# A change to a kernel

A Trainium2 kernel in Tile. Each change is traced through the code before it is run; then its result is given, and at the end why.

## The inputs

The reference program's inputs, by name, type and shape:

~~~text
L0_attn_x: float32 [1, 2048, 512]
L0_attn_ln1_g: float32 [512]
L0_attn_ln1_b: float32 [512]
L0_attn_ln2_g: float32 [512]
L0_attn_ln2_b: float32 [512]
L0_attn_tm_g: float32 [512]
L0_attn_tm_b: float32 [512]
L0_attn_time_decay: float32 [512]
L0_attn_time_first: float32 [512]
L0_attn_Wk: float32 [512, 512]
L0_attn_Wv: float32 [512, 512]
L0_attn_Wr: float32 [512, 512]
L0_attn_Wo: float32 [512, 512]
L0_attn_bo: float32 [512]
L0_attn_cm_g: float32 [512]
L0_attn_cm_b: float32 [512]
L0_attn_Wck: float32 [512, 2048]
L0_attn_Wcv: float32 [2048, 512]
L0_attn_Wcr: float32 [512, 512]
L0_ffn_gate_w: float32 [512, 32]
L0_ffn_e_bias: float32 [32]
L0_ffn_Wu: float32 [32, 512, 256]
L0_ffn_Wd: float32 [32, 256, 512]
L0_ffn_Wsu: float32 [512, 1024]
L0_ffn_Wsd: float32 [1024, 512]
~~~

## The kernel

This version passes the check below. Parts that the changes do not touch are left out, as marked.

~~~python
from contextlib import ExitStack, nullcontext
import concourse.bass as bass
import concourse.tile as tile
from concourse import mybir
from concourse._compat import with_exitstack
from concourse.masks import make_identity
F32 = mybir.dt.float32
F32R = mybir.dt.float32r
F16 = mybir.dt.float16
I32 = mybir.dt.int32
U32 = mybir.dt.uint32
AF = mybir.ActivationFunctionType
ALU = mybir.AluOpType
AX = mybir.AxisListType
PSUM = bass.MemoryType.PSUM
DRAM = bass.MemoryType.DRAM
P = 128
T = 2048
H = 512
NT = T // P
NG = T // 512
HC = H // P
NE = 32
NI = 256
TOPK = 4
NP_MAX = (T * TOPK - NE * (P + 1)) // (2 * P) + NE
NS_MAX = NE
NP_STATIC = 27
NS_STATIC = 27
NB = 2 * NP_MAX + NS_MAX
N_NEAR = 2
EXP_ZERO = -110.0
def run(gen):
    for _ in gen:
        pass
def chain(*gens):
    for gen in gens:
        yield from gen
def weave(main, n_main, side, n_side):
    done = 0
    for k, _ in enumerate(main):
        while done < (k + 1) * n_side / n_main:
            if next(side, "end") == "end":
# ... lines 44 to 49 stand in the diff
    const = ctx.enter_context(tc.tile_pool(name="const", bufs=1))
    dram = ctx.enter_context(tc.tile_pool(name="dram", bufs=1, space=DRAM))
    ps = ctx.enter_context(tc.tile_pool(name="ps", bufs=4, space=PSUM))
    apool = ctx.enter_context(tc.tile_pool(name="apool", bufs=1))
    def wk(name):
        return ps.tile([P, 512], F32, tag="wk", name=name)
    def acc(name):
        return ps.tile([P, 512], F32, tag="acc", name=name)
    def mm3(o, lhs, rhs, start, stop):
        nc.tensor.matmul(o, lhs[0], rhs[0], start=start, stop=False)
        nc.tensor.matmul(o, lhs[0], rhs[1], start=False, stop=False)
        nc.tensor.matmul(o, lhs[1], rhs[0], start=False, stop=stop)
    def lo_of(o, x, hi):
        nc.vector.tensor_tensor(o, x, hi.bitcast(F32), ALU.subtract)
    ident = const.tile([P, P], F32, name="ident")
    make_identity(nc, ident)
    ones = const.tile([P, P], F32, name="ones")
    nc.gpsimd.memset(ones, 1.0)
    mhalf = const.tile([P, 4], F32, name="mhalf")
    nc.gpsimd.memset(mhalf, -0.5)
    dist_i = const.tile([P, NT], I32, name="dist_i")
    nc.gpsimd.iota(dist_i, pattern=[[-P, NT]], base=T - 1, channel_multiplier=-1)
    dist = const.tile([P, NT], F32, name="dist")
    nc.vector.tensor_copy(dist, dist_i)
    def column(name, src):
        t = const.tile([P, HC], F32, name=name)
        with nc.allow_non_contiguous_dma(reason="a vector by partition"):
            nc.scalar.dma_start(t, src.rearrange("(c p) -> p c", p=P))
        return t
    def row(pool, name, src, n=H):
# ... lines 80 to 82 left out
    h_d = dram.tile([T, H], F32, name="h_d")
    y_d = dram.tile([NB * P, H], F32, name="y_d")
    A = [apool.tile([P, H], F32, name=f"A{i}") for i in range(NT)]
    rs0 = const.tile([P, NT], F32, name="rs0")
    nb0 = const.tile([P, NT], F32, name="nb0")
    def rstd(pool, var, eps, name):
        n = var.shape[1]
        ve = pool.tile([P, n], F32, tag="ve", name=f"ve_{name}")
        nc.vector.tensor_scalar_add(ve, var, eps)
        r = pool.tile([P, n], F32, tag="rstd", name=f"rstd_{name}")
        nc.gpsimd.tensor_tensor(r, ve, mhalf[:, :n], ALU.pow)
        return r
    def neg_mul(o, m, r):
        nc.vector.scalar_tensor_tensor(o, m, -1.0, r, ALU.mult, ALU.mult)
    def stats(pool, mv, x):
        st = pool.tile([P, 6], F32, tag="st", name="st")
        nc.vector.bn_stats(st, x)
        nc.vector.bn_aggr(mv, st)
    rt = ctx.enter_context(tc.tile_pool(name="rt", bufs=1))
    oh = [rt.tile([P, 4, TOPK, NE], F16, name=f"oh{g}") for g in range(NG)]
    wj = [rt.tile([P, 4, TOPK], F32, name=f"wj{g}") for g in range(NG)]
    mask = rt.tile([P, NT, NE], F16, name="mask")
    slot_i = rt.tile([P, NT * TOPK], I32, name="slot_i")
# ... lines 106 to 122 stand in the diff
                yield
        mean, var = mv[:, :n, 0], mv[:, :n, 1]
        r = rstd(sm, var, 1e-5, f"a{key}")
        if save is not None:
            nc.vector.tensor_copy(rs0[:, save], r)
            neg_mul(nb0[:, save], mean, r)
        v1 = sm.tile([P, n], F32, tag="v1", name=f"v1_{key}")
        nc.vector.tensor_tensor(v1, var, r, ALU.mult)
        nc.vector.tensor_tensor(v1, v1, r, ALU.mult)
        r1 = rstd(sm, v1, 1e-12, f"b{key}")
# ... lines 133 to 141 stand in the diff
            n2s.append(x1)
            yield
        r2 = rstd(sm, mv2[:, :n, 1], 1e-12, f"c{key}")
        nb2 = sm.tile([P, n], F32, tag="nb2", name=f"nb2_{key}")
        neg_mul(nb2, mv2[:, :n, 0], r2)
        for t in range(n):
            nc.scalar.activation(
# ... lines 149 to 184 stand in the diff
        EB = row(w2, "EB", a["ffn_e_bias"], NE)
        cg = column("cg", a["attn_cm_g"])
# ... lines 187 to 236 stand in the diff
        def prep_a(g, xts):
            n2s = []
            yield from ln_steps(xts, n2s, g, slice(4 * g, 4 * g + 4))
            mix = []
            for c in range(HC):
                pt = wk(f"ptm{g}_{c}")
                for t in range(4):
                    nc.tensor.transpose(
                        pt[:, t * P : (t + 1) * P], n2s[t][:, c * P : (c + 1) * P], ident)
                cs = slice(c, c + 1)
                u = p2.tile([P, 513], F32, tag="tsc", name=f"u{g}_{c}", bufs=3)
                nc.scalar.activation(u[:, 1:512], pt[:, 0:511], AF.Identity, bias=b2[:, cs], scale=k1[:, cs])
                if g == 0:
                    nc.gpsimd.tensor_copy(u[:, 0:1], k0[:, cs])
                else:
                    nc.scalar.activation(u[:, 0:1], prevn[c], AF.Identity, bias=b2[:, cs], scale=k1[:, cs])
                last = const.tile([P, 1], F32, tag=f"lastn{c}", name=f"lastn{g}_{c}", bufs=2)
                nc.scalar.copy(last, pt[:, 511:512])
                prevn[c] = last
                nc.vector.scalar_tensor_tensor(u[:, 0:512], pt, k2[:, cs], u[:, 0:512], ALU.mult, ALU.add)
                mix.append(split(u[:, 0:512], f"m{g}_{c}"))
                yield
            for t in range(4):
                s = slice(t * P, (t + 1) * P)
                pr = wk(f"pr{g}_{t}")
                for c in range(HC):
                    mm3(pr, (mix[c][0][:, s], mix[c][1][:, s]), (wr[0][:, c, :], wr[1][:, c, :]),
                        c == 0, c == HC - 1)
# ... lines 265 to 271 stand in the diff
                xt = load_x(i)
                h0 = p2.tile([P, 513], F32, tag="tsc", name=f"h0_{i}", bufs=3)[:, :H]
                nc.scalar.activation(h0, xt, AF.Identity, bias=nb0[:, i : i + 1], scale=rs0[:, i : i + 1])
                nc.vector.tensor_tensor(A[i], A[i], W2, ALU.mult)
                x2 = p2.tile([P, H], F32, tag="nat", name=f"x2_{i}", bufs=8)
                nc.vector.tensor_tensor(x2, A[i], h0, ALU.add)
                stats(sm, mv[:, t, :], x2)
                nc.gpsimd.tensor_tensor(A[i], x2, xt, ALU.add)
# ... lines 280 to 286 stand in the diff
                nc.vector.scalar_tensor_tensor(x3, x3, r3[:, t : t + 1], B3, ALU.mult, ALU.add)
                stats(sm, mv4[:, t, :], x3)
                yield
            r4 = rstd(sm, mv4[:, :, 1], 1e-12, f"e{g}")
            nb4 = sm.tile([P, 4], F32, tag="nb4", name=f"nb4_{g}")
            neg_mul(nb4, mv4[:, :, 0], r4)
            for t in range(4):
                nc.scalar.activation(x3s[t], x3s[t], AF.Identity,
                                     bias=nb4[:, t : t + 1], scale=r4[:, t : t + 1])
            yield
            xc = []
            for c in range(HC):
                pt = wk(f"ptc{g}_{c}")
# ... lines 300 to 302 left out
                x = p2.tile([P, 513], F32, tag="tsc", name=f"xcf{g}_{c}", bufs=3)
                nc.scalar.activation(
                    x[:, 1:513], pt, AF.Identity, bias=cb[:, c : c + 1], scale=cg[:, c : c + 1])
                last = const.tile([P, 1], F32, tag=f"lastc{c}", name=f"lastc{g}_{c}", bufs=2)
                nc.gpsimd.tensor_copy(last, x[:, 512:513])
                if g == 0:
                    nc.gpsimd.memset(x[:, 0:1], 0.0)
                else:
                    nc.gpsimd.tensor_copy(x[:, 0:1], prevc[c])
                prevc[c] = last
                xc.append(split(x, f"c{g}_{c}"))
# ... lines 314 to 363 stand in the diff
                    raw[:, 0, :].rearrange("p (c n) -> p c n", c=HC),
                    w_up[:, s].rearrange("(c p) n -> p c n", p=P))
            if ic >= 0:
                nc.sync.dma_start(raw[:, 1, :], w_down[ic * P : (ic + 1) * P, :])
            u = slice(0 if ic + 1 < n_ic else 1, 2 if ic >= 0 else 1)
            nc.scalar.copy(hi[:, u, :], raw[:, u, :])
            lo_of(lo[:, u, :], raw[:, u, :], hi[:, u, :])
            ws[ic] = hi, lo
        def up(ic):
            hi, lo = ws[ic - 1]
            pk = wk(f"{name}pk{ic}")
            for c in range(HC):
# ... lines 376 to 387 stand in the diff
            hi, lo = ws.pop(ic)
            kh, kl = ks.pop(ic)
            for t in range(4):
                q = slice(t * P, (t + 1) * P)
                mm3(accs[t], (kh[:, q], kl[:, q]), (hi[:, 1, :], lo[:, 1, :]), ic == 0, ic == n_ic - 1)
        load(-1)
        load(0)
        up(0)
        for ic in range(n_ic):
            if ic + 1 < n_ic:
                up(ic + 1)
# ... lines 399 to 405 stand in the diff
                            compare_op=ALU.is_gt, fill=0.0)
    iota_e = w2.tile([P, NE], F32, name="iota_e")
    ie_i = w2.tile([P, NE], I32, name="ie_i")
    nc.gpsimd.iota(ie_i, pattern=[[1, NE]], base=0, channel_multiplier=0)
    nc.vector.tensor_copy(iota_e, ie_i)
    def cmix(g):
        xc = xcs.pop(g)
        rcs = []
        for t in range(4):
            s = slice(1 + t * P, 1 + (t + 1) * P)
            pr = wk(f"prc{g}_{t}")
            for c in range(HC):
                mm3(pr, (xc[c][0][:, s], xc[c][1][:, s]), (wcr[0][:, c, :], wcr[1][:, c, :]),
                    c == 0, c == HC - 1)
            rc = p2.tile([P, H], F32, tag="rc", name=f"rc{g}_{t}", bufs=4)
            nc.scalar.activation(rc, pr, AF.Sigmoid)
            rcs.append(rc)
# ... lines 423 to 436 stand in the diff
        nb5 = sm.tile([P, 4], F32, tag="nb5", name=f"nb5_{g}")
        neg_mul(nb5, mv[:, :, 0], r5)
        yield
        hs = []
        for t in range(4):
            i = 4 * g + t
            h = p2.tile([P, H], F32, tag="nat", name=f"hn{i}", bufs=8)
# ... lines 444 to 448 left out
        for c in range(HC):
            pt = wk(f"ptg{g}_{c}")
            for t in range(4):
                nc.tensor.transpose(pt[:, t * P : (t + 1) * P], hs[t][:, c * P : (c + 1) * P], ident)
            hT = p2.tile([P, 513], F32, tag="tsc", name=f"hT{g}_{c}", bufs=3)
# ... lines 454 to 456 left out
        lg = p2.tile([P, 513], F32, tag="tsc", name=f"lg{g}", bufs=3)[:NE, :H]
# ... lines 458 to 510 left out
        pr = p2.tile([P, H], F32, tag="nat", name=f"rpr{g}", bufs=8).rearrange("p (t j e) -> p t j e", t=4, j=TOPK)
# ... lines 512 to 515 left out
        V.tensor_reduce(sw, wj[g], AX.X, ALU.add)
        V.tensor_scalar(sw, sw, 1e-20, None, ALU.add)
        V.reciprocal(sw, sw)
        V.tensor_scalar(sw, sw, 2.5, None, ALU.mult)
        V.tensor_tensor(wj[g], wj[g], sw.unsqueeze(2).to_broadcast([P, 4, TOPK]), ALU.mult)
        with nc.allow_low_precision(reason="zeros and ones"):
            V.tensor_reduce(mask[:, 4 * g : 4 * g + 4, :], oht.rearrange("p t j e -> p t e j"), AX.X, ALU.add)
# ... lines 523 to 558 stand in the diff
    nc.gpsimd.affine_select(before, before, pattern=[[1, P]], base=0, channel_multiplier=-1,
                            compare_op=ALU.is_gt, fill=0.0)
    ones16 = rp.tile([P, P], F16, name="ones16")
    nc.gpsimd.memset(ones16, 1.0)
    tmp_i = rp.tile([P, P], I32, name="tmp_i")
    iota_q = rp.tile([P, P], F16, name="iota_q")
    nc.gpsimd.iota(tmp_i, pattern=[[1, P]], base=0, channel_multiplier=0)
    nc.vector.tensor_copy(iota_q, tmp_i)
    tok_ii = rp.tile([P, NT], I32, name="tok_ii")
    nc.gpsimd.iota(tok_ii, pattern=[[P, NT]], base=0, channel_multiplier=1)
    tokf = rp.tile([P, NT], F32, name="tokf")
    nc.vector.tensor_copy(tokf, tok_ii)
    k_i = rp.tile([P, NT], I32, name="k_i")
    nc.gpsimd.iota(k_i, pattern=[[P, NT]], base=0, channel_multiplier=0)
    kf = rp.tile([P, NT], F32, name="kf")
# ... lines 574 to 592 stand in the diff
        nps = rp.tile([P, 2, NE], F32, name="nps")
        V.tensor_reduce(nps[:, 1, :], ge, AX.X, ALU.add)
        V.tensor_reduce(nps[:, 0, :], ge.rearrange("p e (k o) -> p e k o", o=2)[:, :, :, 1], AX.X, ALU.add)
        V.scalar_tensor_tensor(nps[:, 1, :], nps[:, 0, :], -2.0, nps[:, 1, :], ALU.mult, ALU.add)
        V.tensor_scalar(nps[:, 1, :], nps[:, 1, :], 0.0, None, ALU.max)
        yield
        ends = rp.tile([P, 2, NE], F32, name="ends")
# ... lines 600 to 616 left out
        lim = rp.tile([P, NE], F32, name="lim")
        V.tensor_scalar(lim, nps[:, 0, :], 2.0 * P, None, ALU.mult)
        st = rp.tile([P, 2, NE], F32, name="start")
        V.tensor_tensor(st, ends, nps, ALU.subtract)
        V.tensor_scalar(st[:, 0, :], st[:, 0, :], 2.0 * P, None, ALU.mult)
        V.tensor_scalar(st[:, 1, :], st[:, 1, :], float(P), float(2 * NP_MAX * P), ALU.mult, ALU.add)
        V.tensor_tensor(st[:, 1, :], st[:, 1, :], st[:, 0, :], ALU.subtract)
        V.tensor_tensor(st[:, 1, :], st[:, 1, :], lim, ALU.subtract)
# ... lines 625 to 679 stand in the diff
    def gather_x(pool, b):
        xg = pool.tile([P, H], F32, tag="xg", name=f"xg{b}", bufs=4)
        nc.gpsimd.indirect_dma_start(
            out=xg, out_offset=None, in_=h_d[:, :],
            in_offset=bass.IndirectOffsetOnAxis(ap=tok_i[:, b : b + 1], axis=0))
        return xg.rearrange("p (k c) -> p c k", c=4)
    def expert_weights(pool, col, key):
# ... lines 687 to 692 left out
    def split_w(pool, w, perm, key):
        h = pool.tile([P, 2 * H], F32R, tag="ewh", name=f"ewh{key}", bufs=4)
        l = pool.tile([P, 2 * H], F32R, tag="ewl", name=f"ewl{key}", bufs=4)
        hv, lv = perm(h), perm(l)
        nc.scalar.copy(hv, w)
        lo_of(lv, w, hv)
        return h, l
    def relu2(pool, pu, n, key):
# ... lines 701 to 709 stand in the diff
        py = wk(f"py{b}")
        for s in range(2):
            qs = slice(q[s], q[s] + P)
            ws = slice(s * H, (s + 1) * H)
            mm3(py, (k[0][:, qs], k[1][:, qs]), (wd[0][:, ws], wd[1][:, ws]), s == 0, s == 1)
# ... lines 715 to 717 left out
    def pair(pool, p):
        key = f"p{p}"
        wu, wd = expert_weights(pool, p, key)
        xv = [gather_x(pool, 2 * p + u) for u in range(2)]
# ... lines 722 to 725 left out
        xh = pool.tile([P, 2 * H], F32R, tag="exh", name=f"exh{key}")
        xl = pool.tile([P, 2 * H], F32R, tag="exl", name=f"exl{key}")
# ... lines 728 to 749 left out
    def single(pool, n):
        key = f"s{n}"
        b = 2 * NP_MAX + n
        wu, wd = expert_weights(pool, P + n, key)
        xv = gather_x(pool, b)
        yield
        wds = split_w(pool, wd.rearrange("p s n -> p (s n)"), lambda w: w, f"d{key}")
# ... lines 757 to 763 stand in the diff
        uv = wu.rearrange("p c (i s) -> p c s i", s=2)
        for s in range(2):
            for c in range(4):
                nc.tensor.matmul(pu[:, s * P : (s + 1) * P], uv[:, c, s, :], xT[:, c * P : (c + 1) * P],
                                 start=c == 0, stop=c == 3)
        k = relu2(pool, pu, 2 * P, key)
# ... lines 770 to 785 stand in the diff
            if n < NP_STATIC:
# ... lines 787 to 807 stand in the diff
                nc.vector.scalar_tensor_tensor(
                    A[i], yg, wj[g][:, t, j : j + 1], A[i], ALU.mult, ALU.add)
# ... lines 810 to 820 stand in the diff
_NAMES = [
    "attn_x", "attn_ln1_g", "attn_ln1_b", "attn_ln2_g", "attn_ln2_b", "attn_tm_g", "attn_tm_b",
    "attn_time_decay", "attn_time_first", "attn_Wv", "attn_Wr", "attn_Wo", "attn_bo", "attn_cm_g",
    "attn_cm_b", "attn_Wck", "attn_Wcv", "attn_Wcr", "ffn_gate_w", "ffn_e_bias", "ffn_Wu", "ffn_Wd",
    "ffn_Wsu", "ffn_Wsd",
# ... lines 826 to 841 left out
~~~

## The check

Each version is built for the chip and then run in the instruction-level simulator with its race detector on. The run must end, and the outputs must be finite and agree with the reference within bounds. A version can fail by a data race, a semaphore race, a deadlock, NaN or inf, wrong values, a read of memory that it has not written, or a refusal by the build. The simulator fills memory that was never written with NaN and refuses most reads of bytes that still belong to an earlier tile. Tile gives a tile its slot at its first write; tiles of one tag take their slots in the order in which the code first writes them, while other ready work may be reordered; a deadlock over slots is found when the kernel is built. The race detector takes semaphore waits and drains, with what follows from them, as order. Queue order serves between TensorE's matmuls and transposes, except in the row-tile case below; on another engine it does not order a compute instruction's write after an earlier compute instruction's read, whatever the distance. It also counts as data races, when nothing orders them, two engines on one PSUM bank and 32-partition quadrant, reads included; two matmuls from different row tiles of one tiling mode into one bank and quadrant; and two Pool instructions in which different Q7 cores both read or both write the same 16 partitions, the cores being counted from each operand's start partition. A wait on an engine's compute instruction covers its earlier compute instructions. Most reads of SBUF or PSUM bytes last written under another tensor's name are refused, padding included.

## Change 1, to the kernel above

~~~diff
--- before.py
+++ after.py
@@ -44,6 +44,13 @@
                 break
             done += 1
     run(side)
+def place(main, side, plan):
+    for n in plan:
+        for _ in range(n):
+            next(side, None)
+        next(main, None)
+    run(side)
+PLAN = (2, 0, 1, 5, 0, 3, 4, 4, 1, 1, 1)
 @with_exitstack
 def fused_kernel(ctx, tc, a, out):
     nc = tc.nc
@@ -106,17 +113,19 @@
     tok_i = rt.tile([P, NB], I32, name="tok_i")
     eb_i = rt.tile([1, 2 * P], I32, name="eb_i")
     over_i = rt.tile([1, 1], I32, name="over_i")
+    ff = ctx.enter_context(tc.tile_pool(name="ff", bufs=2))
     p2ctx = ctx.enter_context(ExitStack())
     w2 = p2ctx.enter_context(tc.tile_pool(name="w2", bufs=1))
     p2 = p2ctx.enter_context(tc.tile_pool(name="p2", bufs=2))
-    sm = p2ctx.enter_context(tc.tile_pool(name="sm", bufs=2))
+    sm = sm_ = p2ctx.enter_context(tc.tile_pool(name="sm", bufs=2))
     def load_x(i, tag="xt", bufs=5):
         xt = p2.tile([P, H], F32, tag=tag, name=f"{tag}{i}", bufs=bufs)
         nc.sync.dma_start(xt, a["attn_x"][0, i * P : (i + 1) * P, :])
         return xt
-    def ln_steps(xts, n2s, key, save=None):
+    def ln_steps(xts, n2s, key, save=None, sm=None, nat=("nat", 8)):
         n = len(xts)
-        mv = sm.tile([P, 4, 2], F32, tag="mv", name=f"mv0_{key}")
+        sm = sm or sm_
+        mv = sm.tile([P, 4, 2], F32, tag="mv", name=f"mv0_{key}", bufs=4)
         for t in range(n):
             stats(sm, mv[:, t, :], xts[t])
             if t % 2:
@@ -133,9 +142,9 @@
         s1 = sm.tile([P, n], F32, tag="s1", name=f"s1_{key}")
         nc.vector.tensor_tensor(s1, r, r1, ALU.mult)
         yield
-        mv2 = sm.tile([P, 4, 2], F32, tag="mv", name=f"mv1_{key}")
+        mv2 = sm.tile([P, 4, 2], F32, tag="mv", name=f"mv1_{key}", bufs=4)
         for t in range(n):
-            x1 = p2.tile([P, H], F32, tag="nat", name=f"x1_{key}_{t}", bufs=8)
+            x1 = p2.tile([P, H], F32, tag=nat[0], name=f"x1_{key}_{t}", bufs=nat[1])
             nc.vector.scalar_tensor_tensor(x1, xts[t], mv[:, t, 0:1], G1, ALU.subtract, ALU.mult)
             nc.vector.scalar_tensor_tensor(x1, x1, s1[:, t : t + 1], B1, ALU.mult, ALU.add)
             stats(sm, mv2[:, t, :], x1)
@@ -149,36 +158,104 @@
                 n2s[t], n2s[t], AF.Identity, bias=nb2[:, t : t + 1], scale=r2[:, t : t + 1])
         yield
     def split(src, key):
-        h = p2.tile([P, 513], F32R, tag="xh", name=f"xh{key}", bufs=8)
-        nc.scalar.copy(h[:, : src.shape[1]], src)
-        l = p2.tile([P, 513], F32R, tag="xl", name=f"xl{key}", bufs=8)
-        lo_of(l[:, : src.shape[1]], src, h[:, : src.shape[1]])
+        n = src.shape[1]
+        h = ff.tile([P, 513], F32R, tag="xh", name=f"xh{key}", bufs=8)
+        nc.scalar.copy(h[:, :n], src)
+        l = ff.tile([P, 513], F32R, tag="xl", name=f"xl{key}", bufs=8)
+        lo_of(l[:, :n], src, h[:, :n])
         return h, l
     with ExitStack() as w1ctx:
         w1 = w1ctx.enter_context(tc.tile_pool(name="w1", bufs=1))
+        smf = w1ctx.enter_context(tc.tile_pool(name="smf", bufs=1))
         td1 = w1.tile([1, H], F32, name="td1")
         nc.sync.dma_start(td1, a["attn_time_decay"].rearrange("(o h) -> o h", o=1))
-        xnear = []
-        for i in range(NT - N_NEAR, NT):
-            xnear.append(w1.tile([P, H], F32, name=f"xnear{i}"))
-            nc.sync.dma_start(xnear[-1], a["attn_x"][0, i * P : (i + 1) * P, :])
-        x0s = [load_x(i) for i in range(4)]
+        xnear = [load_x(i) for i in range(NT - 2, NT)]
         G1 = row(w2, "G1", a["attn_ln1_g"])
         B1 = row(w2, "B1", a["attn_ln1_b"])
+        wv_raw = []
+        for u in range(2):
+            wv_raw.append(ff.tile([P, 2, H], F32, tag="fraw", name=f"wv_raw{u}"))
+            nc.sync.dma_start(
+                wv_raw[u], a["attn_Wv"][2 * u * P : 2 * (u + 1) * P, :].rearrange("(c p) n -> p c n", p=P))
         TD = row(w1, "TD", a["attn_time_decay"])
         g2 = column("g2", a["attn_tm_g"])
         b2 = column("b2", a["attn_tm_b"])
         tf = column("tf", a["attn_time_first"])
-        wg = w1.tile([P, HC, H], F32, name="wg")
-        nc.sync.dma_start(wg, a["attn_Wv"].rearrange("(c p) n -> p c n", p=P))
+        x0s = [load_x(i) for i in range(3)]
         def split_w(name, src):
             hi, lo = [w2.tile([P, HC, H], F32R, name=f"{name}_{x}") for x in ("hi", "lo")]
             for c in range(HC):
                 raw = p2.tile([P, H], F32, tag="nat", name=f"{name}raw{c}", bufs=8)
                 nc.sync.dma_start(raw, src[c * P : (c + 1) * P, :])
                 nc.scalar.copy(hi[:, c, :], raw)
-                lo_of(lo[:, c, :], raw, hi[:, c, :])
+                nc.gpsimd.tensor_tensor(lo[:, c, :], raw, hi[:, c, :].bitcast(F32), ALU.subtract)
             return hi, lo
+        k0 = const.tile([P, HC], F32, name="k0")
+        k1 = const.tile([P, HC], F32, name="k1")
+        k2 = const.tile([P, HC], F32, name="k2")
+        nc.vector.tensor_tensor(k0, tf, b2, ALU.mult)
+        nc.vector.tensor_scalar(k1, tf, -1.0, 1.0, ALU.mult, ALU.add)
+        nc.vector.tensor_tensor(k1, k1, g2, ALU.mult)
+        nc.vector.tensor_tensor(k2, tf, g2, ALU.mult)
+        tdmax = w1.tile([1, 1], F32, name="tdmax")
+        nc.vector.reduce_max(tdmax, td1, axis=AX.X)
+        far = w1.tile([1, 1], I32, name="far")
+        nc.vector.tensor_scalar(far, tdmax, EXP_ZERO / (N_NEAR * P), None, ALU.is_ge)
+        vm = const.tile([P, HC], F32, name="vm")
+        nc.gpsimd.memset(vm, 0.0)
+        wv = []
+        for u in range(2):
+            hi = ff.tile([P, 2, H], F32R, tag="fhi", name=f"wv_hi{u}")
+            nc.scalar.copy(hi, wv_raw[u])
+            lo = ff.tile([P, 2, H], F32R, tag="flo", name=f"wv_lo{u}")
+            for c in range(2):
+                nc.gpsimd.tensor_tensor(lo[:, c, :], wv_raw[u][:, c, :], hi[:, c, :].bitcast(F32), ALU.subtract)
+            wv.append((hi, lo))
+        def decayed(n2s, i0, decs):
+            for u in range(2):
+                nc.scalar.activation(decs[u], TD, AF.Exp, scale=dist[:, i0 + u : i0 + u + 1])
+            xs = []
+            for b in range(2):
+                pt = wk(f"ptv{i0}_{b}")
+                x = p2.tile([P, 513], F32, tag="tsc", name=f"xv{i0}_{b}", bufs=3)
+                for c in range(2):
+                    for u in range(2):
+                        o = c * 2 * P + u * P
+                        nc.tensor.transpose(pt[:, o : o + P], n2s[u][:, (2 * b + c) * P : (2 * b + c + 1) * P], ident)
+                    k = 2 * b + c
+                    o = slice(c * 2 * P, (c + 1) * 2 * P)
+                    nc.scalar.activation(x[:, o], pt[:, o], AF.Identity, bias=b2[:, k : k + 1], scale=g2[:, k : k + 1])
+                xs.append(split(x[:, 0:512], f"v{i0}_{b}"))
+            for u in range(2):
+                pv = acc(f"v{i0 + u}")
+                for c in range(HC):
+                    o = slice(c % 2 * 2 * P + u * P, c % 2 * 2 * P + (u + 1) * P)
+                    mm3(pv, [x[:, o] for x in xs[c // 2]], [w[:, c % 2, :] for w in wv[c // 2]], c == 0, c == HC - 1)
+                nc.vector.tensor_tensor(decs[u], pv, decs[u], ALU.mult)
+            ps_ = wk(f"vsum{i0}")
+            for hc in range(HC):
+                for u in range(2):
+                    nc.tensor.matmul(ps_[:, hc : hc + 1], decs[u][:, hc * P : (hc + 1) * P], ones[:, 0:1],
+                                     start=u == 0, stop=u == 1)
+            nc.vector.tensor_tensor(vm, vm, ps_[:, :HC], ALU.add)
+        n2s = []
+        near_ln = ln_steps(xnear, n2s, "near")
+        next(near_ln)
+        far_v = nc.values_load(far, min_val=0, max_val=1)
+        with tc.If(far_v > 0):
+            for i in range(0, NT - N_NEAR, 2):
+                n2f, xf, decs = [], [], []
+                for u in range(2):
+                    xf.append(ff.tile([P, H], F32, tag="fkh", name=f"xf{i + u}"))
+                    nc.sync.dma_start(xf[u], a["attn_x"][0, (i + u) * P : (i + u + 1) * P, :])
+                    decs.append(ff.tile([P, H], F32, tag="fkl", name=f"decf{i + u}"))
+                run(ln_steps(xf, n2f, f"f{i}", sm=smf, nat=("rc", 4)))
+                decayed(n2f, i, decs)
+        run(near_ln)
+        wr = split_w("wr", a["attn_Wr"])
+        x0s.append(load_x(3))
+        decayed(n2s, NT - N_NEAR,
+                [p2.tile([P, H], F32, tag="nat", name=f"decn{u}", bufs=8) for u in range(2)])
         BO = row(w1, "BO", a["attn_bo"])
         G3 = row(w2, "G3", a["attn_ln2_g"])
         B3 = row(w2, "B3", a["attn_ln2_b"])
@@ -187,50 +264,6 @@
         cb = column("cb", a["attn_cm_b"])
         gw = w2.tile([P, HC, NE], F32, name="gw")
         nc.scalar.dma_start(gw, a["ffn_gate_w"].rearrange("(c p) e -> p c e", p=P))
-        Dacc = w1.tile([P, H], F32, name="Dacc")
-        nc.gpsimd.memset(Dacc, 0.0)
-        Ms = w1.tile([P, HC, H], F32, name="Ms")
-        nc.gpsimd.memset(Ms, 0.0)
-        k0 = const.tile([P, HC], F32, name="k0")
-        k1 = const.tile([P, HC], F32, name="k1")
-        k2 = const.tile([P, HC], F32, name="k2")
-        nc.vector.tensor_tensor(k0, tf, b2, ALU.mult)
-        nc.vector.tensor_scalar(k1, tf, -1.0, 1.0, ALU.mult, ALU.add)
-        nc.vector.tensor_tensor(k1, k1, g2, ALU.mult)
-        nc.vector.tensor_tensor(k2, tf, g2, ALU.mult)
-        def decayed(M, n2, i, start, stop):
-            d = p2.tile([P, H], F32, tag="nat", name=f"dec{i}", bufs=8)
-            nc.scalar.activation(d, TD, AF.Exp, scale=dist[:, i : i + 1])
-            nc.vector.tensor_tensor(Dacc, Dacc, d, ALU.add)
-            dh, dl = split(d, f"d{i}")
-            nh, nl = split(n2, f"n{i}")
-            for c in range(HC):
-                s = slice(c * P, (c + 1) * P)
-                mm3(M[c], (nh[:, s], nl[:, s]), (dh[:, :H], dl[:, :H]), start, stop)
-        tdmax = w1.tile([1, 1], F32, name="tdmax")
-        nc.vector.reduce_max(tdmax, td1, axis=AX.X)
-        far = w1.tile([1, 1], I32, name="far")
-        nc.vector.tensor_scalar(far, tdmax, EXP_ZERO / (N_NEAR * P), None, ALU.is_ge)
-        far_v = nc.values_load(far, min_val=0, max_val=1)
-        with tc.If(far_v > 0):
-            M2 = [acc(f"M2_{c}") for c in range(HC)]
-            n_far = NT - N_NEAR
-            for i in range(0, n_far, 2):
-                xf = []
-                for k in (i, i + 1):
-                    xf.append(load_x(k, "nat", 8))
-                n2s = []
-                run(ln_steps(xf, n2s, f"f{i}"))
-                for k in (0, 1):
-                    decayed(M2, n2s[k], i + k, i + k == 0, i + k == n_far - 1)
-            for c in range(HC):
-                nc.vector.tensor_tensor(Ms[:, c, :], Ms[:, c, :], M2[c], ALU.add)
-        n2s = []
-        run(ln_steps(xnear, n2s, "near"))
-        M = [acc(f"M{c}") for c in range(HC)]
-        for k in range(N_NEAR):
-            decayed(M, n2s[k], NT - N_NEAR + k, k == 0, k == N_NEAR - 1)
-        wr = split_w("wr", a["attn_Wr"])
         prevn = [None] * HC
         prevc = [None] * HC
         xcs = {}
@@ -265,7 +298,7 @@
                 nc.scalar.activation(A[4 * g + t], pr, AF.Sigmoid)
                 yield
         def prep_b(g):
-            mv = sm.tile([P, 4, 2], F32, tag="mv", name=f"mv3_{g}")
+            mv = sm.tile([P, 4, 2], F32, tag="mv", name=f"mv3_{g}", bufs=4)
             x3s = []
             for t in range(4):
                 i = 4 * g + t
@@ -280,7 +313,7 @@
                 x3s.append(x2)
                 yield
             r3 = rstd(sm, mv[:, :, 1], 1e-12, f"d{g}")
-            mv4 = sm.tile([P, 4, 2], F32, tag="mv", name=f"mv4_{g}")
+            mv4 = sm.tile([P, 4, 2], F32, tag="mv", name=f"mv4_{g}", bufs=4)
             for t in range(4):
                 x3 = x3s[t]
                 nc.vector.scalar_tensor_tensor(x3, x3, mv[:, t, 0:1], G3, ALU.subtract, ALU.mult)
@@ -314,50 +347,23 @@
                 yield
             xcs[g] = xc
         run(prep_a(0, x0s))
-        for c in range(HC):
-            nc.vector.tensor_tensor(Ms[:, c, :], Ms[:, c, :], M[c], ALU.add)
-        bwp = wk("bwp")
-        for hc in range(HC):
-            for c in range(HC):
-                nc.tensor.matmul(
-                    bwp[:, hc : hc + 1], wg[:, c, hc * P : (hc + 1) * P], b2[:, c : c + 1],
-                    start=c == 0, stop=c == HC - 1,
-                )
-        bw = const.tile([P, HC], F32, name="bw")
-        nc.vector.tensor_copy(bw, bwp[:, :HC])
-        pd = wk("pd")
-        for hc in range(HC):
-            nc.tensor.matmul(pd[:, hc : hc + 1], Dacc[:, hc * P : (hc + 1) * P], ones[:, 0:1],
-                             start=True, stop=True)
-        for c in range(HC):
-            nc.vector.scalar_tensor_tensor(
-                Ms[:, c, :], Ms[:, c, :], g2[:, c : c + 1], wg[:, c, :], ALU.mult, ALU.mult)
-        pv = wk("pv")
-        for hc in range(HC):
-            for c in range(HC):
-                nc.tensor.matmul(
-                    pv[:, hc : hc + 1], Ms[:, c, hc * P : (hc + 1) * P], ones[:, 0:1],
-                    start=c == 0, stop=c == HC - 1)
-        vm = w1.tile([P, HC], F32, name="vm")
-        nc.vector.tensor_tensor(vm, bw, pd[:, :HC], ALU.mult)
-        nc.vector.tensor_tensor(vm, vm, pv[:, :HC], ALU.add)
         pw = wk("pw")
         for c in range(HC):
             wo = p2.tile([P, H], F32, tag="nat", name=f"wo{c}", bufs=8)
             nc.sync.dma_start(wo, a["attn_Wo"][c * P : (c + 1) * P, :])
             vb = w1.tile([P, P], F32, tag="vb", name=f"vb{c}", bufs=2)
-            nc.vector.tensor_scalar(vb, ones, vm[:, c : c + 1], None, ALU.mult)
+            nc.scalar.mul(vb, ones, vm[:, c : c + 1])
             nc.tensor.matmul(pw, vb, wo, start=c == 0, stop=c == HC - 1)
         W2 = const.tile([P, H], F32, name="W2")
         nc.vector.tensor_tensor(W2, pw, BO, ALU.add)
         wcr = split_w("wcr", a["attn_Wcr"])
         run(prep_b(0))
-    def ffn(pool, name, n_ic, w_up, w_down, rhs, accs):
+    def ffn(name, n_ic, w_up, w_down, rhs, accs):
         ws, ks = {}, {}
         def load(ic):
-            raw = pool.tile([P, 2, H], F32, tag="fraw", name=f"{name}raw{ic}")
-            hi = pool.tile([P, 2, H], F32R, tag="fhi", name=f"{name}hi{ic}")
-            lo = pool.tile([P, 2, H], F32R, tag="flo", name=f"{name}lo{ic}")
+            raw = ff.tile([P, 2, H], F32, tag="fraw", name=f"{name}raw{ic}")
+            hi = ff.tile([P, 2, H], F32R, tag="fhi", name=f"{name}hi{ic}")
+            lo = ff.tile([P, 2, H], F32R, tag="flo", name=f"{name}lo{ic}")
             if ic + 1 < n_ic:
                 s = slice((ic + 1) * P, (ic + 2) * P)
                 nc.sync.dma_start(
@@ -376,12 +382,12 @@
                 q = slice(c * P, (c + 1) * P)
                 mm3(pk, (hi[:, 0, q], lo[:, 0, q]), (rhs[c][0][:, 0:512], rhs[c][1][:, 0:512]),
                     c == 0, c == HC - 1)
-            r = pool.tile([P, H], F32, tag="fr", name=f"{name}r{ic}")
+            r = ff.tile([P, H], F32, tag="fr", name=f"{name}r{ic}")
             nc.scalar.activation(r, pk, AF.Relu)
             nc.scalar.activation(r, r, AF.Square)
-            kh = pool.tile([P, H], F32R, tag="fkh", name=f"{name}kh{ic}")
+            kh = ff.tile([P, H], F32R, tag="fkh", name=f"{name}kh{ic}")
             nc.vector.tensor_copy(kh, r)
-            kl = pool.tile([P, H], F32R, tag="fkl", name=f"{name}kl{ic}")
+            kl = ff.tile([P, H], F32R, tag="fkl", name=f"{name}kl{ic}")
             lo_of(kl, r, kh)
             ks[ic] = kh, kl
         def down(ic):
@@ -399,7 +405,6 @@
                 load(ic + 1)
             down(ic)
             yield
-    p3 = p2ctx.enter_context(tc.tile_pool(name="p3", bufs=2))
     lt = w2.tile([P, 4, 4], F32, name="lt")
     nc.gpsimd.memset(lt, 1.0)
     nc.gpsimd.affine_select(lt, lt, pattern=[[1, 4], [-1, 4]], base=0, channel_multiplier=0,
@@ -423,14 +428,14 @@
             if t % 2:
                 yield
         vc = [acc(f"vc{g}_{t}") for t in range(4)]
-        yield from ffn(p3, f"c{g}_", 16, a["attn_Wck"], a["attn_Wcv"], xc, vc)
+        yield from ffn(f"c{g}_", 16, a["attn_Wck"], a["attn_Wcv"], xc, vc)
         for t in range(4):
             i = 4 * g + t
             nc.vector.tensor_tensor(rcs[t], rcs[t], vc[t], ALU.mult)
             nc.vector.tensor_tensor(A[i], A[i], rcs[t], ALU.add)
     def route(g):
         V = nc.vector
-        mv = sm.tile([P, 4, 2], F32, tag="mv", name=f"mv5_{g}")
+        mv = sm.tile([P, 4, 2], F32, tag="mv", name=f"mv5_{g}", bufs=4)
         for t in range(4):
             stats(sm, mv[:, t, :], A[4 * g + t])
         r5 = rstd(sm, mv[:, :, 1], 1e-5, f"f{g}")
@@ -523,36 +528,7 @@
         for i in range(4 * g, 4 * g + 4):
             V.tensor_tensor(cum[:, i + 1, :], cum[:, i, :], mask[:, i, :], ALU.add)
         yield
-    def load_h(pool, g, out_):
-        hs = []
-        for t in range(4):
-            i = 4 * g + t
-            h = pool.tile([P, H], F32, tag="nat", name=f"hl{i}", bufs=8 if pool is p2 else 4)
-            nc.sync.dma_start(h, h_d[i * P : (i + 1) * P, :])
-            hs.append(h)
-        for c in range(HC):
-            pt = wk(f"pth{g}_{c}")
-            for t in range(4):
-                nc.tensor.transpose(pt[:, t * P : (t + 1) * P], hs[t][:, c * P : (c + 1) * P], ident)
-            h = pool.tile([P, 513], F32R, tag="xh", name=f"hh{g}_{c}", bufs=8 if pool is p2 else 6)
-            nc.scalar.copy(h[:, 0:512], pt)
-            l = pool.tile([P, 513], F32R, tag="xl", name=f"hlo{g}_{c}", bufs=8 if pool is p2 else 6)
-            lo_of(l[:, 0:512], pt, h[:, 0:512])
-            out_.append((h, l))
-            yield
-    def shared(pool, g, hT):
-        ac = [acc(f"so{g}_{t}") for t in range(4)]
-        yield from ffn(pool, f"s{g}_", 8, a["ffn_Wsu"], a["ffn_Wsd"], hT, ac)
-        for t in range(4):
-            i = 4 * g + t
-            nc.vector.tensor_tensor(A[i], A[i], ac[t], ALU.add)
-    def fill_y():
-        zero = p2.tile([P, H], F32, tag="nat", name="zero", bufs=8)
-        nc.gpsimd.memset(zero, 0.0)
-        for b in list(range(2 * NP_STATIC, 2 * NP_MAX)) + list(range(2 * NP_MAX + NS_STATIC, NB)):
-            nc.scalar.dma_start(y_d[b * P : (b + 1) * P, :], zero)
-            if b % 4 == 3:
-                yield
+        yield from rank_group(g)
     rp = p2ctx.enter_context(tc.tile_pool(name="rp", bufs=1))
     before = rp.tile([P, P], F16, name="before")
     nc.gpsimd.memset(before, 1.0)
@@ -574,19 +550,74 @@
     nc.vector.tensor_copy(kf, k_i)
     cum = rp.tile([P, NT + 1, NE], F16, name="cum")
     nc.gpsimd.memset(cum[:, 0, :], 0.0)
+    rank = rp.tile([P, NT, NE], F32, name="rank")
+    qs = [rp.tile([P, 4 * TOPK], F32, name=f"qs{g}") for g in range(NG)]
+    def rank_group(g):
+        V = nc.vector
+        ts = slice(4 * g, 4 * g + 4)
+        pk = wk(f"prank{g}")
+        nc.tensor.matmul(pk[:, : 4 * NE], before, mask[:, ts, :].rearrange("p t e -> p (t e)"), start=True, stop=False)
+        nc.tensor.matmul(pk[:, : 4 * NE], ones16, cum[:, ts, :].rearrange("p t e -> p (t e)"), start=False, stop=True)
+        nc.scalar.copy(rank[:, ts, :].rearrange("p t e -> p (t e)"), pk[:, : 4 * NE])
+        yield
+        rj = pick(rank, g, f"rank{g}")
+        q_i = rp.tile([P, 4 * TOPK], I32, tag="q_i", name=f"q_i{g}")
+        V.tensor_copy(q_i, rj)
+        V.tensor_scalar(q_i, q_i, P - 1, None, ALU.bitwise_and)
+        V.tensor_copy(qs[g], q_i)
+        yield
+    def pick(x, g, key):
+        pr = p2.tile([P, H], F32, tag="nat", name=f"pick{key}", bufs=8)
+        pr = pr.rearrange("p (t j e) -> p t j e", t=4, j=TOPK)
+        nc.vector.tensor_tensor(
+            pr, oh[g], x[:, 4 * g : 4 * g + 4, :].unsqueeze(2).to_broadcast([P, 4, TOPK, NE]), ALU.mult)
+        r = rp.tile([P, 4 * TOPK], F32, tag="picked", name=f"picked{key}", bufs=4)
+        nc.vector.tensor_reduce(r.rearrange("p (t j) -> p t j", t=4), pr, AX.X, ALU.add)
+        return r
+    qh_space = [w.rearrange("p c n -> p (c n)").bitcast(F16) for w in wr]
+    def qh_of(k):
+        return qh_space[k // 32][:, k % 32 * P : (k % 32 + 1) * P]
+    def spread_q(g):
+        for k in range(4 * TOPK * g, 4 * TOPK * (g + 1)):
+            c = k % (4 * TOPK)
+            nc.vector.tensor_scalar(qh_of(k), iota_q, qs[g][:, c : c + 1], tokf[:, k // TOPK : k // TOPK + 1],
+                                    ALU.is_equal, ALU.mult)
+            if k % 4 == 3:
+                yield
+    def load_h(pool, tag, bufs, g, out_):
+        hs = []
+        for t in range(4):
+            i = 4 * g + t
+            h = pool.tile([P, H], F32, tag=tag, name=f"hl{i}", bufs=bufs)
+            nc.sync.dma_start(h, h_d[i * P : (i + 1) * P, :])
+            hs.append(h)
+        for c in range(HC):
+            pt = wk(f"pth{g}_{c}")
+            for t in range(4):
+                nc.tensor.transpose(pt[:, t * P : (t + 1) * P], hs[t][:, c * P : (c + 1) * P], ident)
+            out_.append(split(pt, f"h{g}_{c}"))
+            yield
+    def shared(g, hT):
+        ac = [acc(f"so{g}_{t}") for t in range(4)]
+        yield from ffn(f"s{g}_", 8, a["ffn_Wsu"], a["ffn_Wsd"], hT, ac)
+        for t in range(4):
+            i = 4 * g + t
+            nc.vector.tensor_tensor(A[i], A[i], ac[t], ALU.add)
+    def fill_y():
+        zero = p2.tile([P, H], F32, tag="nat", name="zero", bufs=8)
+        nc.gpsimd.memset(zero, 0.0)
+        for b in list(range(2 * NP_STATIC, 2 * NP_MAX)) + list(range(2 * NP_MAX + NS_STATIC, NB)):
+            nc.scalar.dma_start(y_d[b * P : (b + 1) * P, :], zero)
+            if b % 4 == 3:
+                yield
     def slots():
         V = nc.vector
         def wide(name):
             return p2.tile([P, H], F32, tag="nat", name=name, bufs=8)
-        pk = wk("prank")
-        nc.tensor.matmul(pk, before, mask.rearrange("p t e -> p (t e)"), start=True, stop=False)
-        nc.tensor.matmul(pk, ones16, cum[:, :NT, :].rearrange("p t e -> p (t e)"), start=False, stop=True)
         pc = wk("pcnt")
         nc.tensor.matmul(pc[:, :NE], ones16, cum[:, NT, :], start=True, stop=True)
         cnt = rp.tile([P, NE], F32, name="cnt")
         V.tensor_copy(cnt, pc[:, :NE])
-        rank = wide("rank")
-        nc.scalar.copy(rank, pk)
         ge = wide("ge").rearrange("p (e k) -> p e k", e=NE)
         V.tensor_tensor(ge, cnt.unsqueeze(2).to_broadcast([P, NE, NT]),
                         kf.unsqueeze(1).to_broadcast([P, NE, NT]), ALU.is_gt)
@@ -625,55 +656,49 @@
         def by_e(x):
             return x.unsqueeze(1).to_broadcast([P, NT, NE])
         slot = wide("slot").rearrange("p (t e) -> p t e", e=NE)
-        rv = rank.rearrange("p (t e) -> p t e", e=NE)
-        V.tensor_tensor(slot, rv, by_e(lim), ALU.is_ge)
+        V.tensor_tensor(slot, rank, by_e(lim), ALU.is_ge)
         V.tensor_tensor(slot, slot, by_e(st[:, 1, :]), ALU.mult)
-        V.tensor_tensor(rv, rv, by_e(st[:, 0, :]), ALU.add)
-        V.tensor_tensor(slot, slot, rv, ALU.add)
-        yield
-        sj = rp.tile([P, NT, TOPK], F32, name="sj")
+        V.tensor_tensor(rank, rank, by_e(st[:, 0, :]), ALU.add)
+        V.tensor_tensor(slot, slot, rank, ALU.add)
+        yield
+        n = NT * TOPK
+        sj = rp.tile([P, n], F32, name="sj")
         for g in range(NG):
-            pr = wide(f"spr{g}").rearrange("p (t j e) -> p t j e", t=4, j=TOPK)
-            for t in range(4):
-                V.tensor_tensor(pr[:, t], oh[g][:, t],
-                                slot[:, 4 * g + t].unsqueeze(1).to_broadcast([P, TOPK, NE]), ALU.mult)
-            V.tensor_reduce(sj[:, 4 * g : 4 * g + 4, :], pr, AX.X, ALU.add)
-            yield
-        n = NT * TOPK
-        sjf = sj.rearrange("p t j -> p (t j)")
-        V.tensor_copy(slot_i, sjf)
+            gs = slice(4 * TOPK * g, 4 * TOPK * (g + 1))
+            V.tensor_copy(sj[:, gs], pick(slot, g, f"slot{g}"))
+        V.tensor_copy(slot_i, sj)
         b_i = rp.tile([P, n], I32, name="b_i")
         V.tensor_scalar(b_i, slot_i, 7, None, ALU.logical_shift_right)
         bf = rp.tile([P, n], F32, name="bf")
         V.tensor_copy(bf, b_i)
-        qf = rp.tile([P, n], F32, name="qf")
-        V.scalar_tensor_tensor(qf, bf, -float(P), sjf, ALU.mult, ALU.add)
-        yield
+        yield
+        yield from spread_q(3)
         ptok = wk("ptok")
         for k in range(n):
-            i = k // TOPK
-            qh = rp.tile([P, P], F16, tag="qh", name=f"qh{k}", bufs=4)
-            V.tensor_scalar(qh, iota_q, qf[:, k : k + 1], None, ALU.is_equal)
             bh = rp.tile([P, NB], F16, tag="bh", name=f"bh{k}", bufs=4)
-            V.tensor_scalar(bh, iota_q[:, :NB], bf[:, k : k + 1], tokf[:, i : i + 1],
-                            ALU.is_equal, ALU.mult)
-            nc.tensor.matmul(ptok[:, :NB], qh, bh, start=k == 0, stop=k == n - 1)
-            if k % 4 == 3:
+            V.tensor_scalar(bh, iota_q[:, :NB], bf[:, k : k + 1], None, ALU.is_equal)
+            nc.tensor.matmul(ptok[:, :NB], qh_of(k), bh, start=k == 0, stop=k == n - 1)
+            if k % 16 == 15:
                 yield
         V.tensor_copy(tok_i, ptok[:, :NB])
         yield
     def prep(g):
         yield from prep_a(g, [load_x(4 * g + t) for t in range(4)])
         yield from prep_b(g)
-    N_PREP, N_ROUTE, N_CMIX, N_SLOTS = 31, 8, 18, 25
-    hT0 = []
+    N_PREP, N_ROUTE, N_CMIX = 29, 11, 18
+    hT = [[] for _ in range(NG)]
     weave(cmix(0), N_CMIX, prep(1), N_PREP)
     weave(cmix(1), N_CMIX, chain(prep(2), route(0)), N_PREP + N_ROUTE)
     weave(cmix(2), N_CMIX, chain(prep(3), route(1)), N_PREP + N_ROUTE)
-    weave(cmix(3), N_CMIX, chain(route(2), load_h(p2, 0, hT0), fill_y()), N_ROUTE + 4 + 12)
-    weave(shared(p3, 0, hT0), 8, chain(route(3), slots()), N_ROUTE + N_SLOTS)
+    weave(cmix(3), N_CMIX,
+          chain(route(2), spread_q(0), spread_q(1), spread_q(2), load_h(p2, "nat", 8, 0, hT[0]), fill_y()),
+          N_ROUTE + 3 * 4 + 4 + 6)
+    s1 = shared(1, hT[1])
+    place(chain(shared(0, hT[0]), s1), chain(route(3), load_h(p2, "nat", 8, 1, hT[1]), slots()), PLAN)
+    run(load_h(p2, "nat", 8, 2, hT[2]))
     p2ctx.close()
     wloads = []
+    KB = 2
     def expert_of(col):
         with tc.issue_after(wloads[-2].ins) if len(wloads) > 1 else nullcontext():
             return nc.sync.value_load(eb_i[0:1, col : col + 1], min_val=0, max_val=NE - 1)
@@ -701,9 +726,9 @@
         r = pool.tile([P, H], F32, tag="er", name=f"er{key}")
         nc.scalar.activation(r[:, :n], pu[:, :n], AF.Relu)
         nc.scalar.activation(r[:, :n], r[:, :n], AF.Square)
-        kh = pool.tile([P, H], F32R, tag="ekh", name=f"ekh{key}")
+        kh = pool.tile([P, H], F32R, tag="ekh", name=f"ekh{key}", bufs=KB)
         nc.vector.tensor_copy(kh[:, :n], r[:, :n])
-        kl = pool.tile([P, H], F32R, tag="ekl", name=f"ekl{key}")
+        kl = pool.tile([P, H], F32R, tag="ekl", name=f"ekl{key}", bufs=KB)
         lo_of(kl[:, :n], r[:, :n], kh[:, :n])
         return kh, kl
     def down_y(pool, k, q, wd, b):
@@ -757,7 +782,7 @@
         px = wk(f"px{key}")
         for c in range(4):
             nc.tensor.transpose(px[:, c * P : (c + 1) * P], xv[:, c, :], ident)
-        xT = pool.tile([P, 2 * H], F32, tag="exT", name=f"exT{key}")[:, :H]
+        xT = pool.tile([P, H], F32, tag="exT", name=f"exT{key}")
         nc.scalar.copy(xT, px)
         yield
         pu = wk(f"pu{key}")
@@ -770,16 +795,15 @@
         yield
         down_y(pool, k, (0, P), wds, b)
         yield
+    DEEP = (0, 1, 2, 3)
+    ORDER = (1, 2, 3, 0)
     def pipelined(blocks):
-        live, depth = [], 4
-        blocks = list(blocks)
-        for k in range(len(blocks) + depth - 1):
-            for d in reversed(range(depth)):
-                if 0 <= k - d < len(blocks):
-                    next(blocks[k - d])
+        for k in range(len(blocks) + DEEP[3]):
+            for d in ORDER:
+                if 0 <= k - DEEP[d] < len(blocks):
+                    next(blocks[k - DEEP[d]])
             yield
     with ExitStack() as p4ctx:
-        pf = p4ctx.enter_context(tc.tile_pool(name="pf", bufs=2))
         pe = p4ctx.enter_context(tc.tile_pool(name="pe", bufs=2))
         blocks = []
         for n in range(max(NP_STATIC, NS_STATIC)):
@@ -787,21 +811,19 @@
                 blocks.append(pair(pe, n))
             if n < NS_STATIC:
                 blocks.append(single(pe, n))
-        hT1 = []
-        weave(pipelined(blocks), len(blocks) + 3, chain(load_h(pf, 1, hT1), shared(pf, 1, hT1)), 13)
+        weave(pipelined(blocks), len(blocks) + DEEP[3], s1, 6)
         over_v = nc.values_load(over_i, min_val=0, max_val=1)
         wloads.clear()
         with tc.If(over_v > 0):
             run(pipelined([pair(pe, n) for n in range(NP_STATIC, NP_MAX)]
                           + [single(pe, n) for n in range(NS_STATIC, NS_MAX)]))
     with ExitStack() as p5ctx:
-        pf = p5ctx.enter_context(tc.tile_pool(name="pf2", bufs=2))
         pc = p5ctx.enter_context(tc.tile_pool(name="pc", bufs=2))
         def combine(i, store):
             g, t = i // 4, i % 4
             for j in range(TOPK):
                 k = i * TOPK + j
-                yg = pc.tile([P, H], F32, tag="yg", name=f"yg{k}", bufs=12)
+                yg = pc.tile([P, H], F32, tag="yg", name=f"yg{k}", bufs=16)
                 nc.gpsimd.indirect_dma_start(
                     out=yg, out_offset=None, in_=y_d[:, :],
                     in_offset=bass.IndirectOffsetOnAxis(ap=slot_i[:, k : k + 1], axis=0))
@@ -810,11 +832,9 @@
             if store:
                 nc.scalar.dma_start(out[0, i * P : (i + 1) * P, :], A[i])
             yield
-        hT2, hT3 = [], []
-        run(load_h(pf, 2, hT2))
-        weave(shared(pf, 2, hT2), 8, chain(*[combine(i, True) for i in range(8)]), 8)
-        run(load_h(pf, 3, hT3))
-        weave(shared(pf, 3, hT3), 8,
+        weave(shared(2, hT[2]), 8,
+              chain(load_h(pc, "hn", 4, 3, hT[3]), *[combine(i, True) for i in range(8)]), 12)
+        weave(shared(3, hT[3]), 8,
               chain(*[combine(i, True) for i in range(8, 12)], *[combine(i, False) for i in range(12, NT)]), 8)
         for i in range(12, NT):
             nc.scalar.dma_start(out[0, i * P : (i + 1) * P, :], A[i])
~~~

### Trace

1. Hunks in order.
- `place` and `PLAN` are new: 11 entries, a schedule at trace time.
- Pool `ff` (bufs=2) is opened outside `p2ctx`. `ln_steps` gains `sm` and `nat` arguments. Tag `mv` goes to 4 slots.
- `split` now takes tags `xh`/`xl` from `ff`.
- In `w1ctx`: new pool `smf` (bufs=1); `xnear` comes from tag `xt`; `wv_raw` sits in `fraw`, its halves in `fhi`/`flo`. `split_w` subtracts on Pool.
- New `decayed` uses PSUM tags `wk`/`acc` and adds into `vm`. The old `Dacc`, `Ms`, `wg`, `M` and `bw` blocks go.
- `vb` moves to ScalarE.
- `ffn` takes its tiles from `ff`; `p3`, `pf` and `pf2` go.
- `rank_group`, `pick`, `qh_space` (a view of `wr`) and `spread_q` are new, and `slots` is reworked.
- Weaves change: `s1` is shared between `place` and the expert weave. `exT` shrinks, `KB`, `DEEP` and `ORDER` appear, `yg` has 16 slots, and `load_h(…, 3, …)` moves into `pc`.

2. `xt` slots. `xnear` takes 2 of 5 and `x0s` takes 3. `x0s.append(load_x(3))` is the sixth and needs the slot of `xnear[0]`, last read by the `x1` step of `run(near_ln)`. That step is traced earlier and needs no later tile. This closes.

3. `decayed`, `i0 = 14`. `pt` columns are `c*256 + u*128`, and the matmul slice is `c % 2 * 2 * P + u * P`, the same layout. The `Identity` activation applies `g2` and `b2` by feature. For each `u`, `pv` is [tokens, H], multiplied by `decs[u]`. The matmul with `ones[:, 0:1]` sums over tokens into column `hc` of `ps_`. Each column's group is closed before the next start flag clears the bank's bits, and the Trainium skill's PSUM page says those bits are cleared without touching data. `vm` starts at 0.0 by memset. The algebra matches the old `bw*D + …` form. PSUM holds at most 2 `acc` tiles and a few `wk` tiles.

4. Slots in the far branch. `run(ln_steps(xf, n2f, f"f{i}", sm=smf, nat=("rc", 4)))` makes `sm` equal `smf` through `sm = sm or sm_`. The pool is `tc.tile_pool(name="smf", bufs=1)`. Which tags of `smf` need two live tiles? For `i = 0`, `n = 2`:
- `mv0_f0` and `mv1_f0`: tag `mv`, explicit `bufs=4`. Fine.
- `r = rstd(sm, var, 1e-5, "af0")`: inside, `r = pool.tile([P, n], F32, tag="rstd", name=f"rstd_{name}")`, with no `bufs`, so one slot. Its first write is the Pool `pow`.
- `v1` reads `r` twice.
- `r1 = rstd(sm, v1, 1e-12, "bf0")`: a second tile of tag `rstd` in the same pool, whose first write is again the `pow`.
- `nc.vector.tensor_tensor(s1, r, r1, ALU.mult)` reads both.

5. Is `r` free before the first write of `r1`? A tile is released only after all its accessors, and the `s1` multiply is an accessor of `r`. That multiply needs `r1`, whose `pow` needs the only `rstd` slot of `smf`, which `r` holds. So `pow(r1)` waits for the release of `r`, the release waits for `s1`, and `s1` waits for `pow(r1)`. No reordering helps, since every edge is a data or slot edge. `near` escapes because `sm` has `bufs=2`. Only `smf` has one slot, and the printed lines give no other `bufs` for `rstd`. The `tc.If` does not remove the instructions from scheduling, so whether `far_v` is 0 at run time makes no difference: the cycle stands when the kernel is built.

6. Other one-slot tags of `smf`. `ve` is read only by its `pow`, so the next `ve` can follow. `r2` would take `rstd` after `s1`. Only the pair `r`/`r1` closes a cycle.

7. `qh_space`. Each half of `wr` is 4*512*4 = 8192 bytes per partition, or 4096 F16 values, which is 32 blocks of 128. `k = 0..63` gives `k // 32` in {0, 1}, in bounds. The last read of `wr` is in `prep_a(3)`, traced in the `cmix(2)` weave. `spread_q(0)` writes in the `cmix(3)` weave, so Tile sees the write after the read. The bytes stay under the tile's name. Starts are multiples of 128, so `rank & 127` is the old `qf`. Token numbers up to 2047 are exact in F16.

8. `rank_group(g)` reads `cum[:, 4g..4g+3]` and `mask` for the group. The `cum` loop of `route(g)` writes up to `4g+4` before `yield from rank_group(g)`. This closes.

9. `xh`/`xl` in `ff`, 8 slots. Mix tiles (4) plus the previous `xc` (4) fill it. `hT[0]` takes the slots of `xc(2)`, `hT[1]` those of `xc(3)`, `hT[2]` those of `hT[0]` after `shared(0)`, and `hT[3]` those of `hT[1]`. No slot cycle if `s1` runs as intended.

10. `place` and `s1`. Main is `chain(shared(0, …), s1)`. `shared(0)` yields 8 times, so steps 9, 10 and 11 advance `s1` by 3. Before step 9 the side has moved 2+0+1+5+0+3+4+4+1 = 20 steps, past the 11 counted for `route(3)` and the 4 of `load_h`, so `hT[1]` is full. Is `s1` still alive afterwards? The chain object is suspended at `yield from gen`, where `gen` is `s1`, and its only references end when `place` returns. Python then closes the chain, and closing a generator suspended in `yield from` closes the inner one as well. `s1` is therefore finished after 3 of its 8 yields, and `weave(pipelined(blocks), …, s1, 6)` gets `"end"` at once.

11. Effect of step 10: the remaining `down` steps of group 1 and `nc.vector.tensor_tensor(A[i], A[i], ac[t], ALU.add)` for `i = 4..7` are never emitted. A kernel that got through the build would leave rows 512 to 1023 without the shared expert.

12. Space: several pools have left-out lines, so the total cannot be formed. `w1` loses `wg`, `Ms`, `Dacc` and the two `xnear` tiles (22 KiB), while `ff` mostly takes over tiles from `p2`, `p3` and `pf`. Operands: Pool `tensor_tensor` on SBUF in `split_w` is legal, and no Pool instruction in the new lines names PSUM.

13. Ranking. The slot cycle of step 5 is certain on every schedule and is met while building. The lost half of `shared(1)` in step 10 is also certain. The forecast is a deadlock over the single `rstd` slot of `smf`, reported by the build, with step 10's loss of `s1` standing behind it.

Verdict before the run: it deadlocks (chance of passing: 3 in 100).

### Result

The version deadlocked.

~~~text
DeadlockException: Deadlock detected!
Tile decf2_319 (needed by I-364, InstActivation from kernel.py::216) is waiting for a slot of tag 'fkl' of pool 'ff' (bufs=2); all of that tag's slots are held by decf0_208, decf1_211.
Tile rstd_bf0_228 (needed by I-229, InstTensorTensor from kernel.py::100) is waiting for a slot of tag 'rstd' of pool 'smf' (bufs=1); all of that tag's slots are held by rstd_af0_221.
Tile xf4_428 (needed by I-429, InstDMACopy from kernel.py::250) is waiting for a slot of tag 'fkh' of pool 'ff' (bufs=2); all of that tag's slots are held by xf2_317, xf3_320.
If the tiles on a line above must be live at the same time, raise bufs= for their tag or give some of them another tag.
  line 858, in kernel: with tile.TileContext(nc) as tc:
~~~

## Trying a fix

Step 5: `rstd_bf0_228` waits for the single `smf` slot held by `rstd_af0_221`; the `fkh`/`fkl` lines follow from that stall. The tag needs two slots, as `sm` already gives it. Step 10's closed `s1` is mended too, by naming one chain for both consumers.

~~~diff
--- before.py
+++ after.py
@@ -97,5 +97,5 @@
         ve = pool.tile([P, n], F32, tag="ve", name=f"ve_{name}")
         nc.vector.tensor_scalar_add(ve, var, eps)
-        r = pool.tile([P, n], F32, tag="rstd", name=f"rstd_{name}")
+        r = pool.tile([P, n], F32, tag="rstd", name=f"rstd_{name}", bufs=2)
         nc.gpsimd.tensor_tensor(r, ve, mhalf[:, :n], ALU.pow)
         return r
@@ -694,6 +694,6 @@
           chain(route(2), spread_q(0), spread_q(1), spread_q(2), load_h(p2, "nat", 8, 0, hT[0]), fill_y()),
           N_ROUTE + 3 * 4 + 4 + 6)
-    s1 = shared(1, hT[1])
-    place(chain(shared(0, hT[0]), s1), chain(route(3), load_h(p2, "nat", 8, 1, hT[1]), slots()), PLAN)
+    s1 = chain(shared(0, hT[0]), shared(1, hT[1]))
+    place(s1, chain(route(3), load_h(p2, "nat", 8, 1, hT[1]), slots()), PLAN)
     run(load_h(p2, "nat", 8, 2, hT[2]))
     p2ctx.close()
~~~

With two slots, `r` and `r1` coexist until `s1` is formed, and `r2` follows into the slot of `r`. Only `smf` grows, by one padded slot. The named chain outlives `place`, so the five remaining yields of group 1 and its additions to `A[i]` are emitted. What remains open is the SBUF total, the left-out stages under the new `ORDER`, and any fault the deadlock hid. Chance of passing: 72 in 100.

The patched version was refused by the build.

~~~text
DOES NOT COMPILE: [INTERNAL_ERROR] [NCC_INLA001] Unhandled exception with message: === BIR verification failed ===
Reason: Instruction output is consumed by FP32r matmult I-1241 but is not rounded to FP32r
Instruction: I-5296
Opcode: TensorScalarPtr
Instruction Source: (TensorScalarPtr: I-5296)Source Kernel "kernel:"File "kernel.py",line 583
Output index: 0
Argument AP:
Access Pattern: [[4096,128],[1,128]]
Offset: 0
Memory Location: {wr_hi_1017}@SB<0,134880>(128x8192)#Internal DebugInfo: <wr_hi_1017||[128, 4, 512]>
[cut]
~~~

### A second try, on top of the first

The run shows the first fault gone and a hidden one behind it: the kernel now reaches BIR verification. I-5296 is the `tensor_scalar` of `spread_q`. Its pattern of 4096 elements by partition, 128 written at offset 0, is `qh_of(0)`: the F16 view that `qh_space` makes of the 8192-byte `wr_hi`. That tile is F32R, and I-1241, likely a matmul of `prep_a`, reads it. The verifier wants this writer of such a tile to round to FP32r, and judges the tile whatever the order, so step 7's write after the last read does not help. The 64 blocks need F16 tiles of their own. 16 KiB more may not fit, so eight tiles of 2048 bytes reuse spent slots: four of `xt`, idle after `prep(3)`, and four of `rc`, freed by `cmix(3)`. The `wr_lo` half goes too.

~~~diff
--- before.py
+++ after.py
@@ -575,9 +575,12 @@
         nc.vector.tensor_reduce(r.rearrange("p (t j) -> p t j", t=4), pr, AX.X, ALU.add)
         return r
-    qh_space = [w.rearrange("p c n -> p (c n)").bitcast(F16) for w in wr]
+    qh_space = []
     def qh_of(k):
-        return qh_space[k // 32][:, k % 32 * P : (k % 32 + 1) * P]
+        return qh_space[k // 8][:, k % 8 * P : (k % 8 + 1) * P]
     def spread_q(g):
+        tag, bufs = ("xt", 5) if g < 2 else ("rc", 4)
         for k in range(4 * TOPK * g, 4 * TOPK * (g + 1)):
+            if k % 8 == 0:
+                qh_space.append(p2.tile([P, 2 * H], F16, tag=tag, name=f"qh{k // 8}", bufs=bufs))
             c = k % (4 * TOPK)
             nc.vector.tensor_scalar(qh_of(k), iota_q, qs[g][:, c : c + 1], tokf[:, k // TOPK : k // TOPK + 1],
~~~

No F16 write reaches an F32R tile any more, and the tags keep their slot counts and sizes. The two `rc` tiles of group 2 wait for the last additions of `cmix(3)`, which need nothing from them, so no cycle closes. Each tile takes eight blocks, all written before `ptok` reads them. The risks are left-out users of `xt` or `rc`, the new Pool writes of F32R tiles, and values or races that no run has reached yet. Chance of passing: 73 in 100.

The patched version passed the check.

The run confirms that two `rstd` slots and separate F16 tiles satisfy slot ordering and the verifier, and that the outputs agree; the patched version was not run on a chip. Both faults are cured. The reuse of `wr` is given up, and group 2's writes now wait for `cmix(3)`. The named chain was not tested alone. That `xt` and `rc` have no other users there rested on left-out lines. `smf` with `bufs=2` would be another place.

## Why change 1 failed

The rule, from the first message and Tile's release of a tile after its last use: tiles of one tag that must be live at the same time need that many slots. Here one instruction, the `s1` multiply, reads both `r` and `r1`. Before the change, the far branch used `sm`, whose two slots held both.

The second rule, inferred from the verifier's message and the order in the code: a tile that an FP32r matmul reads may not be written by a `tensor_scalar` that does not round to FP32r, even one placed after the last read, through a view of another dtype. The message shows one such write, in `wr_hi`; it does not show whether the test goes by whole tile or by the bytes read, and the patch moves every F16 write away, so it does not tell the two apart. Before the change each `qh` was a tile of its own in `rp`, and `wr` was written only by `split_w`.

On a chip. The build stops while the instructions are being ordered, so no program exists and nothing reaches a chip.

The trace in hindsight. Steps 4 and 5 decided the first message. The counts of steps 7 and 10 hold: 32 blocks per half of `wr`, 20 side steps before main step 9, 3 of 8 yields of `s1`.

The forecast missed what the deadlock hid. Step 7 weighed bounds, order and the tile's name for the view of `wr`, but not the dtype that the matmuls ask of its writers, and the second build refused it. Step 10's loss of `s1` was mended before any run could show it, so the runs neither confirm nor refute it. The space total that step 12 left open did not stop the patched version.

To carry over. When a helper is handed a new pool with fewer slots, list for each tag without its own `bufs` the tiles that must be live at the same time, such as those that one instruction reads together, and compare their number with the new count, even inside a `tc.If` branch. When a spent tile is reused through a view, check its dtype rules as well as its size and order: a `tensor_scalar` that writes a tile that an FP32r matmul reads has to round to FP32r.
